# A change to a kernel

A Trainium2 kernel in raw Bass. Each change is traced through the code before it is run; then its result is given, and at the end why.

## The inputs

From the reference program:

~~~python
kernel_name = 'mk_perceiver_d2_seqx_r4_be4b20'
~~~

The reference program's inputs, by name, type and shape:

~~~text
x: float32 [1, 256, 512]
ctx_512: float32 [1, 4096, 128]
L0_xattn_Wq: float32 [512, 512]
L0_xattn_Wkv_expand: float32 [1024, 128]
L0_xattn_Wout: float32 [512, 512]
L0_attn_Wq: float32 [512, 512]
L0_attn_bq: float32 [512]
L0_attn_Wk: float32 [128, 512]
L0_attn_bk: float32 [128]
L0_attn_Wv: float32 [128, 512]
L0_attn_bv: float32 [128]
L0_attn_Wo: float32 [512, 512]
L0_attn_bo: float32 [512]
L0_attn_qn_w: float32 [32]
L0_attn_kn_w: float32 [32]
L0_attn_scale: float32 []
L0_ffn_router_w: float32 [32, 512]
L0_ffn_w_gate: float32 [32, 512, 192]
L0_ffn_w_up: float32 [32, 512, 192]
L0_ffn_w_down: float32 [32, 192, 512]
L1_xattn_Wq: float32 [2048, 512]
L1_xattn_w_kc_q: float32 [16, 128, 384]
L1_xattn_w_kc_kv: float32 [16, 128, 128]
L1_xattn_W_qr: float32 [16, 384, 64]
L1_xattn_W_kr: float32 [16, 128, 64]
L1_xattn_Wo: float32 [512, 2048]
L1_attn_W_in: float32 [512, 2320]
L1_attn_conv_w: float32 [4, 1280]
L1_attn_conv_b: float32 [1280]
L1_attn_dt_bias: float32 [16]
L1_attn_A_log: float32 [16]
L1_attn_D: float32 [16]
L1_attn_norm_scale: float32 [1024]
L1_attn_W_out: float32 [1024, 512]
L1_ffn_w_gate_up: float32 [2816, 512]
L1_ffn_w_down: float32 [512, 1408]
~~~

## The kernel

This version passes the check below. Parts that the changes do not touch are left out, as marked.

~~~python
from contextlib import ExitStack
import concourse.bass as bass
from concourse import mybir
P = 128
D = 512
KT = D // P
T = 256
NT = T // P
CD = 128
L = 4096
NH, HD = 16, 32
KVH = 4
# ... lines 13 to 20 left out
XH, XK, XQ, XR = 16, 128, 384, 64
# ... lines 22 to 24 left out
NCH = L // CH
# ... lines 26 to 38 left out
XP = XH // 2
SLOTS = 2 * NCH
# ... lines 41 to 52 left out
        self.engine, self.sem, self.n, self.base = engine, sem, 0, 0
# ... lines 54 to 59 left out
        self.sem, self.before, n = sem, {}, 0
# ... lines 61 to 65 left out
def perceiver(nc, a, out):
    ctx = ExitStack()
    with ctx:
# ... lines 69 to 72 left out
        PS = ctx.enter_context(nc.psum_tensor("PS", [P, 8, 512], F32))
# ... lines 74 to 140 left out
        qr = A("qr", [P, XP, T])
# ... lines 142 to 144 left out
        both = arena
# ... lines 146 to 152 left out
        pH, pL = (A(n, [P, 2, 4, T], F32R) for n in ("pH", "pL"))
# ... lines 154 to 176 left out
        after = A("after", [P, P]); upto = A("upto", [P, T]); gm = A("gm", [P, 3 * P])
# ... lines 178 to 219 left out
        t_done = sem("t_done"); pH_ready = sem("pH_ready"); pL_ready = sem("pL_ready"); v_done = sem("v_done")
        cT_ready = sem("cT_ready"); vX_ps = sem("vX_ps"); vX_ready = sem("vX_ready"); oX_ps = sem("oX_ps"); oX_added = sem("oX_added")
# ... lines 222 to 242 left out
        def wait(eng, s, value):
            if not (isinstance(value, int) and value <= 0):
                eng.wait_ge(s, value)
# ... lines 246 to 261 left out
        def _(sp):
# ... lines 263 to 282 left out
            def gate_up_weights(n, b):
                wait(sp, wL_ready, 2 * n - 2)
                sp.dma_start(rawG[:, b], a["wg"][n]).then_inc(raw_in[b], 16)
                sp.dma_start(rawU[:, b], a["wu"][n]).then_inc(raw_in[b], 16)
            def down_weights(n, b):
                wait(sp, d_ready, n - 1)
# ... lines 289 to 298 left out
            def token_weights(n, i, b):
                wait(sp, hw_ready, n - 1)
# ... lines 301 to 333 left out
            for n in range(XH):
# ... lines 335 to 340 left out
                if n % 2 and n >= 5 and (n - 1) // 2 < XP:
# ... lines 342 to 346 left out
            sp.wait_ge(qr_ready, XP)
# ... lines 348 to 364 left out
            for p in range(XP):
                sp.wait_ge(wint_ready, 2 * p + 1)
                if p + 1 < XP:
                    load_rows(2 * p + 1)
                store_rows(2 * p)
                if p + 2 < XP:
                    sp.wait_ge(wkrL_ready, p + 1)
                    sp.dma_start(wkr[:, p % 2], a["wkr"][p + 2]).then_inc(wkr_in, 16)
                if p + 1 == XP:
                    sp.wait_ge(sX_ps, XP * SLOTS)
# ... lines 375 to 378 left out
                if p + 1 < XP:
# ... lines 380 to 402 left out
        def _(pool):
# ... lines 404 to 435 left out
            for t in range(NT):
                for heads, w in ((slice(0, NH), 0), (slice(NH, NQK), 1)):
                    n = heads.stop - heads.start
                    even, odd = (wn[:, w, :].rearrange("p (i two) -> p i two", two=2)[:, :, e].unsqueeze(1).broadcast_to([P, n, HALF]) for e in range(2))
                    c, sn = (f[:, t, :].unsqueeze(1).broadcast_to([P, n, HALF]) for f in (cosB, sinB))
                    pool.tensor_tensor(tab[:, t, 0, heads, :, 0], even, c, ALU.mult)
                    pool.tensor_tensor(tab[:, t, 0, heads, :, 1], odd, sn, ALU.mult)
                    pool.tensor_tensor(tab[:, t, 1, heads, :, 0], even, sn, ALU.mult)
                    pool.tensor_tensor(tab[:, t, 1, heads, :, 1], odd, c, ALU.mult).then_inc(tabs_ready, 1)
# ... lines 445 to 465 left out
            def split_down(n, i, b):
                pool.wait_ge(dH_ready, n + 1)
                pool.tensor_tensor(dL[:, b].rearrange("p m n -> p (m n)"), rawD[:, b], dH[:, b].rearrange("p m n -> p (m n)").bitcast(F32),
                                   ALU.subtract).then_inc(d_ready, 1)
            def pool_pair(n, i, b):
                pool.wait_ge(hu_ready, n + 1)
                pool.wait_ge(wb_in[b], (i + 1) * 64)
                wait(pool, hL_ready, n)
# ... lines 474 to 481 left out
            pool.tensor_tensor(kvL[:], kvr[:], kvH[:].bitcast(F32), ALU.subtract).then_inc(kvL_ready, 1)
            def low_parts(p):
                pool.wait_ge(wkrH_ready, p + 1)
                pool.tensor_tensor(wkrL[:, p % 2], wkr[:, p % 2], wkrH[:, p % 2].bitcast(F32), ALU.subtract).then_inc(wkrL_ready, 1)
                pool.wait_ge(qsH_ready, p + 1)
                pool.tensor_tensor(qsL[:, p % 2], qr[:, p], qsH[:, p % 2].bitcast(F32), ALU.subtract).then_inc(qsL_ready, 1)
            def round_rows(n):
                pool.wait_ge(winv_ready, n + 1)
                if n < JOBS1:
# ... lines 491 to 493 left out
                    wait(pool, wint_stored, STORED[n])
                    pool.tensor_tensor(wint1[:], wrow1[:], row_rounding, ALU.subtract).then_inc(wint_ready, 1)
                else:
                    step(pool.tensor_scalar(wrow2[:], wrow2[:], winv[:, 0:1], ROUND, ALU.mult, ALU.add))
                    wait(pool, wint_stored, STORED[n])
                    pool.tensor_tensor(wint2[:], wrow2[:], rounding[:, 0:1].broadcast_to([P, FF]), ALU.subtract).then_inc(wint_ready, 1)
# ... lines 500 to 502 left out
            pool.wait_ge(qr_ready, XP)
            for n in range(JOBS):
                round_rows(n)
                if n % 2 == 0 and n // 2 + 2 < XP:
# ... lines 507 to 521 left out
            def pool_ssm(n, i, b):
                wait(pool, d_ps, n - 1)
# ... lines 524 to 539 left out
        def _(act):
# ... lines 541 to 571 left out
            def split_gate_up(n, i, b):
                act.wait_ge(raw_in[b], (i + 1) * 32)
                wait(act, gu_done, n - 1)
# ... lines 575 to 582 left out
            def squares(t):
                act.wait_ge(qkv_ready, t + 1)
                wait(act, msq, t)
# ... lines 586 to 607 left out
            def split_down(n, i, b):
                act.wait_ge(rawD_in[b], (i + 1) * 16)
                wait(act, down_done, n - 1)
                act.activation(dH[:, b].rearrange("p m n -> p (m n)"), rawD[:, b], ACT.Copy).then_inc(dH_ready, 1)
            def act_pair(n, i, b):
# ... lines 613 to 619 left out
                wait(act, hu_ready, n)
                act.activation(sg[:], PS[:, 3 * b:3 * b + 3, 0:T], ACT.Silu).then_inc(sg_ready, 1)
                act.wait_ge(hw_ready, n + 1)
                wait(act, down_done, n - 1)
# ... lines 624 to 639 left out
            def high_parts(p):
                act.wait_ge(wkr_in, 16 * max(p, 1))
                wait(act, key_ps, (p - 2) * NCH + NCH)
                act.activation(wkrH[:, p % 2], wkr[:, p % 2], ACT.Copy).then_inc(wkrH_ready, 1)
            def high_query(p):
                wait(act, qr_ready, p + 1)
                wait(act, sX_ps, (p - 2) * SLOTS + SLOTS)
                act.activation(qsH[:, p % 2], qr[:, p], ACT.Copy).then_inc(qsH_ready, 1)
            def high_keys(p, c):
                act.wait_ge(key_ps, p * NCH + c + 1)
                wait(act, sX_ps, (p - 1) * SLOTS + 2 * c + 2)
# ... lines 651 to 657 left out
            for n in range(XH):
                act.wait_ge(p1_done, n + 1)
                wait(act, p2_done, n - 1)
# ... lines 661 to 667 left out
            ranks_out(XP - 2)
            high_keys(0, NCH - 1)
            ranks_out(XP - 1)
# ... lines 671 to 673 left out
            def first_exps(p):
                wait(act, csum_done, p - 1)
# ... lines 676 to 679 left out
            def contexts_out(p):
                act.wait_ge(v_done, SLOTS * p + SLOTS)
# ... lines 682 to 687 left out
            for p in range(XP):
                for j in range(SLOTS):
                    act.wait_ge(t_done, SLOTS * p + j + 1)
                    wait(act, v_done, SLOTS * p + j - 1)
                    act.activation(pH[:, j % 2], PS[:, 2 + 2 * (j % 2):4 + 2 * (j % 2), :].rearrange("p k (h t) -> p (k h) t", t=T),
                                   ACT.Copy).then_inc(pH_ready, 1)
# ... lines 694 to 697 left out
                    if j % 2 and j + 1 < SLOTS and p + 1 < XP:
                        high_keys(p + 1, (j + 1) // 2)
                    if j == SLOTS - 2 and p + 2 < XP:
                        high_keys(p + 2, 0)
                    if j == 6 and p + 2 < XP:
                        high_parts(p + 2)
                        high_query(p + 2)
                    if j + 2 < SLOTS:
                        for q in range(NT):
                            exps(p, j % 2, q, j // 2 + 1)
                if p + 1 < XP:
                    first_exps(p + 1)
            contexts_out(XP - 1)
            values_out(XP - 1)
# ... lines 712 to 734 left out
            def act_ssm(n, i, b):
                act.wait_ge(d_ps, n + 1)
                wait(act, mh_ready, n - 1)
# ... lines 738 to 772 left out
        def _(dve):
# ... lines 774 to 778 left out
            def ln_apply(k, t):
                dve.wait_ge(ln_rstd, NT * k + t + 1)
                dve.tensor_scalar(xn[:, t, :], x[:, t, :], ln_mv[:, t, 0:1], ln_rs[:, t:t + 1], ALU.subtract, ALU.mult).then_inc(xn_ready, 1)
# ... lines 782 to 839 left out
            def split_gate_up(n, b):
                for j, (raw, hi, lo) in enumerate(((rawG, gH, gL), (rawU, uH, uL))):
                    dve.wait_ge(wH_ready, n * 2 + (j + 1))
                    dve.tensor_tensor(lo[b][:].rearrange("p k m n -> p (k m n)"), raw[:, b],
                                      hi[b][:].rearrange("p k m n -> p (k m n)").bitcast(F32), ALU.subtract).then_inc(wL_ready, 1)
            split_gate_up(0, 0)
            dve.wait_ge(tabs_ready, 2 * NT)
            for t in range(NT):
                dve.wait_ge(qkv_ready, t + 1)
                src = qkv[:, t, 0:NQK * HD].rearrange("p (h d) -> p h d", d=HD)
                dve.tensor_tensor(ab[:, 0], src, tabs[:, t, 0], ALU.mult).then_inc(dve_step, 1)
                step.n += 1
                dve.wait_ge(sq_ready, t + 1)
                step(dve.tensor_reduce(ms[:, t, :], sq[:], AX.X, ALU.add))
                dve.tensor_scalar(ms[:, t], ms[:, t], 1.0 / HD, RMS_EPS, ALU.mult, ALU.add).then_inc(msq, 1)
                step(dve.tensor_tensor(ab[:, 1], src, tabs[:, t, 1], ALU.mult))
                out2, ab2, bb2 = (f.rearrange("p h (i two) -> p h i two", two=2) for f in (qk[:, t], ab[:, 0], ab[:, 1]))
                dve.tensor_tensor(out2[:, :, :, 0], ab2[:, :, :, 0], ab2[:, :, :, 1], ALU.subtract).then_inc(dve_step, 1)
                dve.tensor_tensor(out2[:, :, :, 1], bb2[:, :, :, 0], bb2[:, :, :, 1], ALU.add).then_inc(dve_step, 1)
                step.n += 2
                dve.wait_ge(rms_ready, t + 1)
                step(dve.reciprocal(rms[:, t, :], rms[:, t, :]))
                dve.tensor_tensor(qk[:, t], qk[:, t], rms[:, t, :].unsqueeze(2).broadcast_to([P, NQK, HD]), ALU.mult).then_inc(qk_ready, 1)
            attention(1)
            for q in range(NT):
                residual(1, q)
                if q == NT - 1:
                    dve.sem_inc(x_done, 1)
                ln_stats(q)
            for t in range(NT):
                ln_apply(2, t)
            for t in range(NT):
                dve.wait_ge(xH_ready, t + 1)
                half = slice(t * P, (t + 1) * P)
                dve.tensor_tensor(xL[:, :, half], xnT[:, :, half], xH[:, :, half].bitcast(F32), ALU.subtract).then_inc(xL_ready, 1)
            def dve_pair(n, i, b):
                if not (isinstance(n, int) and n == PAIRS - 1):
                    split_gate_up(n + 1, 1 - b)
                dve.wait_ge(sg_ready, n + 1)
                wait(dve, hw_ready, n)
                dve.tensor_tensor(hu[:], sg[:], PS[:, 3 * b:3 * b + 3, T:2 * T], ALU.mult).then_inc(hu_ready, 1)
                dve.wait_ge(hH_ready, n + 1)
                dve.tensor_tensor(hL[:, b], hw[:], hH[:, b].bitcast(F32), ALU.subtract).then_inc(hL_ready, 1)
            dve.wait_ge(router_pe.sem, router_pe.at("logit_ps", 1))
            logits = PS[:, 6, 0:NT * NE].rearrange("p (t e) -> p t e", e=NE)
            dve.tensor_reduce(lmx[:], logits, AX.X, ALU.max, negate=True).then_inc(router_dve.sem, 1)
            dve.wait_ge(router_act.sem, router_act.at("ex_ready", 1))
            for t in range(NT):
                step(dve.max(top[:, t], ex[:, t]))
                step(dve.match_replace(rest[:, t], top[:, t], ex[:, t], 0.0))
            step(dve.tensor_tensor(rest[:], ex[:], rest[:], ALU.subtract))
            step(dve.tensor_reduce(wsum[:], rest[:], AX.X, ALU.add))
            step(dve.reciprocal(wsum[:], wsum[:]))
            step(dve.tensor_tensor(wt[:], rest[:], wsum[:].unsqueeze(2).broadcast_to([P, NT, NE]), ALU.mult))
            dve.sem_inc(router_dve.sem, 1)
            pairs(dve, dve_pair)
            dve.wait_ge(down_done, PAIRS)
            for t in range(NT):
                step(dve.tensor_tensor(x[:, t, :], x[:, t, :], PS[:, 6 + t, :], ALU.add))
            dve.sem_inc(x_done, 1)
            layer_norm(3)
            for c in range(NCH):
                dve.wait_ge(kvTH_ready, c + 1)
                dve.tensor_tensor(kvTL[:, c * CH:(c + 1) * CH], PS[:, c % 4, :], kvTH[:, c * CH:(c + 1) * CH].bitcast(F32),
                                  ALU.subtract).then_inc(kvTL_ready, 1)
            dve.wait_ge(qtab_in, 32)
            def rotated(n):
                b = n % 2
                dve.wait_ge(p2_done, n + 1)
                wait(dve, qb_ready, n)
                big = PS[:, 2 + 2 * b:4 + 2 * b, :].rearrange("p k (h t) -> p (k h) t", t=T)
                dve.tensor_tensor(qm1[:], big[:, 0:QT], cosQ[:], ALU.mult)
                dve.tensor_tensor(qm2[:, 0], big[:, 1], sinQ[:, 0], ALU.mult)
                dve.tensor_tensor(qm2[:, 1], big[:, 0], sinQ[:, 1], ALU.mult)
                dve.tensor_tensor(qm2[0:LEFT, 2], big[LEFT:P, 2], sinQ[LEFT:P, 2], ALU.mult)
                dve.tensor_tensor(qm2[LEFT:P, 2], big[0:LEFT, 2], sinQ[0:LEFT, 2], ALU.mult).then_inc(qm_ready, 1)
                dve.wait_ge(qm_ready, n + 1)
                wait(dve, p3_done, (n - 4) // 2 + 1)
                dve.tensor_tensor(qb[:, n % 4], qm1[:], qm2[:], ALU.add).then_inc(qb_ready, 1)
            def low_keys(p, c):
                dve.wait_ge(keyH_ready, p * NCH + c + 1)
                at = slice(c * CH, (c + 1) * CH)
                dve.tensor_tensor(keyL[:, at], PS[:, 7, :], keyH[:, at].bitcast(F32), ALU.subtract).then_inc(keyL_ready, 1)
            for n in range(XH):
# ... lines 924 to 933 stand in the diff
                        dve.wait_ge(sX_out, 2 * (p * SLOTS + s) + h + 1)
                        dve.tensor_reduce(nmX[:, p % 2, h, q:q + 1], cmax[:, h, q], AX.X, ALU.max, negate=True).then_inc(nm_ready, 1)
            def add_out(p, h, q, bank):
                k = 4 * p + 2 * h + q
                dve.wait_ge(oX_ps, k + 1)
                dve.wait_ge(recX_ready, p + 1)
                wait(dve, oX_added, k)
                dve.scalar_tensor_tensor(x[:, q, :], PS[:, bank, :], recX[:, p % 2, NT * h + q:NT * h + q + 1], x[:, q, :], ALU.mult, ALU.add).then_inc(oX_added, 1)
            def row_max(n, half):
                if half == 0:
                    dve.wait_ge(wrow_in, 16 * (n + 1))
                if n < JOBS1:
                    ins = dve.tensor_reduce(wmax[:, half:half + 1], wrow1[:, half], AX.X, ALU.max, apply_absolute_value=True)
                else:
                    ins = dve.tensor_reduce(wmax[:, half:half + 1], wrow2[:, half * FF // 2:(half + 1) * FF // 2], AX.X, ALU.max, apply_absolute_value=True)
                if half:
                    step(ins)
                    if n >= JOBS1:
                        step(dve.tensor_tensor(wmax[:, 0:1], wmax[:, 0:1], wmax[:, 1:2], ALU.max))
                    wait(dve, wint_stored, STORED[n])
                    dve.tensor_scalar(wscale[:], wmax[:], 1.0 / QMAX, QEPS, ALU.mult, ALU.max).then_inc(wscale_ready, 1)
                    dve.wait_ge(wscale_ready, n + 1)
                    dve.reciprocal(winv[:], wscale[:]).then_inc(winv_ready, 1)
            for s in range(SLOTS):
                scores_out(0, s)
                if s == 2:
                    low_keys(1, 0)
            for half in range(2):
                row_max(0, half)
# ... lines 963 to 976 stand in the diff
                        row_max(2 * p + 1, j // 2)
                    if p + 1 < XP and j in (12, 14):
                        row_max(2 * p + 2, (j - 12) // 2)
                    if j == SLOTS - 1 and p + 1 < XP:
                        scores_out(p + 1, SLOTS - 1)
                dve.wait_ge(exp_done, 2 * SLOTS * (p + 1))
                dve.tensor_reduce(recX[:, p % 2], csum[:, p % 2], AX.X, ALU.add).then_inc(csum_done, 1)
                dve.wait_ge(csum_done, p + 1)
                dve.reciprocal(recX[:, p % 2], recX[:, p % 2]).then_inc(recX_ready, 1)
            for h in range(2):
                for q in range(NT):
                    add_out(XP - 1, h, q, 2 * h + q)
            dve.wait_ge(oX_added, NT * XH)
            dve.sem_inc(x_done, 1)
            dve.wait_ge(wint_ready, JOBS)
            layer_norm(4)
            def row_scales(scale, inverse, src):
                step(dve.tensor_reduce(scale, src, AX.X, ALU.max, apply_absolute_value=True))
                step(dve.tensor_scalar(scale, scale, 1.0 / QMAX, QEPS, ALU.mult, ALU.max))
                step(dve.reciprocal(inverse, scale))
            def turned_weights(n, b):
                dve.wait_ge(wqT_ps, n + 1)
                dve.tensor_copy(wturned[:, 0:SH * BG * P].rearrange("p (n d) -> p n d", n=SH)[:, n], PSb[:, 4 + b, :]).then_inc(wqT_ready, 1)
            dve.wait_ge(ssm_in, 96)
            dve.wait_ge(ssm_pe.sem, ssm_pe.at("dt", 1))
            step(dve.tensor_tensor(dtv[:], PS[:, 5, 0:NT * SH].rearrange("p (t h) -> p t h", h=SH),
                                   dtb[:].unsqueeze(1).broadcast_to([P, NT, SH]), ALU.add))
            step(dve.scalar_tensor_tensor(dta[:], dtv[:], -1.0, dtv[:], ALU.mult, ALU.max))
            dve.sem_inc(ssm_dve.sem, 1)
            dve.wait_ge(ssm_act.sem, ssm_act.at("dte", 2))
            step(dve.tensor_scalar(dts[:], dte[:], 2.0, None, ALU.add))
            step(dve.reciprocal(dts[:], dts[:]))
            step(dve.tensor_tensor(dts[:], dte[:], dts[:], ALU.mult))
            step(dve.tensor_tensor(dtq[:], dts[:], dts[:], ALU.mult))
            step(dve.tensor_scalar(dtp[:], dtq[:], 1.0 / 15, 1.0 / 13, ALU.mult, ALU.add))
            for k in (11, 9, 7, 5, 3, 1):
                step(dve.tensor_tensor(dtp[:], dtp[:], dtq[:], ALU.mult))
                step(dve.tensor_scalar(dtp[:], dtp[:], 1.0 / k, None, ALU.add))
            step(dve.scalar_tensor_tensor(dtp[:], dts[:], 2.0, dtp[:], ALU.mult, ALU.mult))
            step(dve.scalar_tensor_tensor(dtv[:], dtv[:], 0.0, dtp[:], ALU.max, ALU.add))
            step(dve.scalar_tensor_tensor(av[:], dtv[:], -1.0, alog[:].unsqueeze(1).broadcast_to([P, NT, SH]), ALU.mult, ALU.mult))
            dve.sem_inc(ssm_dve.sem, 1)
            for m in range(0, CT, 2):
                for k in range(1, CONV):
                    for c in (m, m + 1):
                        if k == 1:
                            dve.wait_ge(ssm_act.sem, ssm_act.at("tap", c + 1))
                        ins = dve.scalar_tensor_tensor(cv[:, c], xp[:, c, k:k + T], cw[:, c, k:k + 1], cv[:, c], ALU.mult, ALU.add)
                        if c == m:
                            ins.then_inc(dve_step, 1)
                            step.n += 1
                    step(ins)
                dve.sem_inc(ssm_dve.sem, 2)
            dve.wait_ge(ssm_pe.sem, ssm_pe.at("g", 1))
            dve.wait_ge(ssm_consts, 2)
            step(dve.tensor_tensor(gm[:, 0:T], PS[:, 1, 0:T], upto[:], ALU.mult))
            step(dve.tensor_tensor(gm[:, T:], PS[:, 1, T:T + P], upto[:, 0:P], ALU.mult))
            for t in range(NT):
                dve.wait_ge(ssm_act.sem, ssm_act.at("xs", t + 1))
                dve.tensor_tensor(xdt[:, t].rearrange("p (h c) -> p h c", c=HP), xs[:, t].rearrange("p (h c) -> p h c", c=HP),
                                  dtv[:, t].unsqueeze(2).broadcast_to([P, SH, HP]), ALU.mult).then_inc(ssm_dve.sem, 1)
            def dve_ssm(n, i, b):
                dve.wait_ge(decay_ready, n + 1)
                wait(dve, y_ps, n - 1)
                dve.tensor_tensor(mh[:, b], decay[:, b], gm[:], ALU.mult).then_inc(mh_ready, 1)
                if not (isinstance(n, int) and n < 3):
                    turned_weights(n - 3, 1 - b)
            pairs(dve, dve_ssm, 2)
            dve.wait_ge(skip_ready, NT)
            dve.wait_ge(zs_ready, NT)
            dve.wait_ge(y_ps, SH)
            for t in range(NT):
                step(dve.tensor_tensor(y[:, t], y[:, t], PS[:, 2 * t:2 * t + 2, :].rearrange("p b n -> p (b n)"), ALU.add))
                dve.tensor_tensor(y[:, t], y[:, t], zs[:, t], ALU.mult).then_inc(late_dve.sem, 1)
            dve.wait_ge(late_act.sem, late_act.at("ss", 1))
            step(dve.tensor_scalar(ss[:], ss[:], 1.0 / DI, LN_EPS, ALU.mult, ALU.add))
            dve.sem_inc(late_dve.sem, 1)
            dve.wait_ge(yrs_ready, 1)
            dve.wait_ge(late_pe.sem, late_pe.at("yo", 1))
            for t in range(NT):
# ... lines 1057 to 1088 left out
        def _(pe):
# ... lines 1090 to 1222 left out
            def gate_up(n, i, b):
                pe.wait_ge(wL_ready, n * 2 + 2)
                wait(pe, hu_ready, n - 1)
# ... lines 1226 to 1272 left out
            def p1(n, i, b):
                pe.wait_ge(wqX_in[b], (i + 1) * 16)
                wait(pe, qh_ready, n - 1)
# ... lines 1276 to 1278 left out
            def p2(n, i, b):
                pe.wait_ge(kcq_in[b], (i + 1) * 16)
                pe.wait_ge(qh_ready, n + 1)
                wait(pe, qm_ready, n - 1)
# ... lines 1283 to 1286 left out
            def p3(m):
                pe.wait_ge(wr2_in[m % 2], (m // 2 + 1) * 32)
                pe.wait_ge(qb_ready, 2 * m + 2)
                wait(pe, qr_ready, m)
                for j in range(QT):
                    for h in range(2):
                        mm = pe.matmul(PS[XR * h:XR * h + XR, 6, (m % 2) * T:(m % 2 + 1) * T], wqr[:, 2 * (m % 2) + h, j, :], qb[:, 2 * (m % 2) + h, j, :],
                                       start=(j == 0), stop=(j == QT - 1), skip_group_check=True)
                mm.then_inc(p3_done, 1)
            def keys(p, c):
                if c == 0:
                    pe.wait_ge(wkrL_ready, p + 1)
                for j, (w, v) in enumerate(((wkrH, kvTH), (wkrH, kvTL), (wkrL, kvTH))):
                    mm = pe.matmul(PS[:, 7, :], w[:, p % 2, :], v[:, c * CH:(c + 1) * CH], start=(j == 0), stop=(j == 2))
                mm.then_inc(key_ps, 1)
            pe.wait_ge(kvTL_ready, NCH)
            p1(0, 0, 0)
            for n in range(XH):
                if n + 1 < XH:
                    p1(n + 1, (n + 1) // 2, (n + 1) % 2)
                if n % 2 and n >= 3:
                    p3((n - 3) // 2)
                p2(n, n // 2, n % 2)
                if n % 2:
                    wait(pe, keyL_ready, n // 2)
                    keys(0, n // 2)
            p3(XP - 1)
            def scores(p, s):
                c, q = s // 2, s % 2
                if s == 0:
                    pe.wait_ge(qsL_ready, p + 1)
                if q == 0:
                    pe.wait_ge(keyL_ready, p * NCH + c + 1)
                wait(pe, sX_out, 2 * (p * SLOTS + s))
                for j, (w, v) in enumerate(((qsH, keyH), (qsH, keyL), (qsL, keyH))):
                    for h in range(2):
                        rank = slice(XR * h, XR * h + XR)
                        mm = pe.matmul(PS[:, h, :], w[rank, p % 2, q * P:(q + 1) * P], v[rank, c * CH:(c + 1) * CH], start=(j == 0), stop=(j == 2),
                                       skip_group_check=True)
                mm.then_inc(sX_ps, 1)
            def turn(p, j):
                h, c = j % 2, j // 2
                wait(pe, pL_ready, SLOTS * p + j - 1)
                for q in range(NT):
                    pe.wait_ge(exp_done, 2 * SLOTS * p + (2 * q + h + 1 if c == 0 else 2 * j + q + 1))
                    for m in range(4):
                        at = (m % 2) * T + q * P
                        mm = pe.transpose(PS[:, 2 + 2 * (j % 2) + m // 2, at:at + P], sp_[:, h, q, (4 * c + m) * P:(4 * c + m + 1) * P], ident[:])
                mm.then_inc(t_done, 1)
            def weigh(p, j):
                h, c = j % 2, j // 2
                pe.wait_ge(pL_ready, SLOTS * p + j + 1)
                if c == 0:
                    wait(pe, cT_ready, p)
                for m in range(4):
                    for k, (w, v) in enumerate(((kvH, pH), (kvH, pL), (kvL, pH))):
                        mm = pe.matmul(PS[:, 6, h * T:(h + 1) * T], w[:, 4 * c + m, :], v[:, j % 2, m, :],
                                       start=(j == 0 and m == 0 and k == 0), stop=(c == NCH - 1 and m == 3 and k == 2), skip_group_check=True)
                mm.then_inc(v_done, 1)
            def values(p):
                pe.wait_ge(wo2_in, (p + 1) * 32)
                pe.wait_ge(cT_ready, p + 1)
                for h in range(2):
                    mm = pe.matmul(PS[:, 7, h * T:(h + 1) * T], kcv[:, h, :], cT[:, h, :], start=True, stop=True)
                mm.then_inc(vX_ps, 1)
            def head_out(p, h, q, bank):
                pe.matmul(PS[:, bank, :], vT[:, h, q * P:(q + 1) * P], woX[:, h, :], start=True, stop=True).then_inc(oX_ps, 1)
            for s in range(SLOTS):
                scores(0, s)
                if s == 1:
                    wait(pe, keyL_ready, NCH)
                    keys(1, 0)
            for p in range(XP):
                more = p + 1 < XP
                for j in range(SLOTS):
                    turn(p, j)
                    if j and more:
                        scores(p + 1, j - 1)
                    if p and j == 2:
                        if more:
                            pe.wait_ge(keyL_ready, (p + 1) * NCH + 2)
                        values(p - 1)
                    if p and j in (4, 6, 8, 10):
                        pe.wait_ge(vX_ready, p)
                        if more:
                            pe.wait_ge(keyL_ready, (p + 1) * NCH + j // 2 + 1)
                        head_out(p - 1, (j - 4) // 4, (j - 4) // 2 % 2, 7)
                    if j % 2 and j + 1 < SLOTS and more:
                        pe.wait_ge(keyL_ready, (p + 1) * NCH + (j + 1) // 2)
                        if p:
                            pe.wait_ge(vX_ready, p - (j < 3))
                            wait(pe, oX_added, 4 * (p - 1) + min(max((j - 3) // 2, 0), 4))
                        keys(p + 1, (j + 1) // 2)
                    if j:
                        weigh(p, j - 1)
                    if j == SLOTS - 2 and p + 2 < XP:
                        pe.wait_ge(keyL_ready, (p + 2) * NCH)
                        keys(p + 2, 0)
                    if j == SLOTS - 1 and more:
                        scores(p + 1, SLOTS - 1)
                weigh(p, SLOTS - 1)
            values(XP - 1)
            pe.wait_ge(vX_ready, XP)
            for h in range(2):
                for q in range(NT):
                    head_out(XP - 1, h, q, 2 * h + q)
            stay_awake(14, 7)
            for t in range(NT):
                turn_tile(4, t, 4)
            pe.wait_ge(xnT_ready, 5 * NT)
            pe.wait_ge(win_in, 32)
            for t in range(NT):
                for kt in range(KT):
                    mm = pe.matmul(PS[:, 5, t * SH:(t + 1) * SH], xnT[:, kt, t * P:(t + 1) * P], win[:, kt, DI + XBC:DIN], start=(kt == 0), stop=(kt == KT - 1))
            mm.then_inc(ssm_pe.sem, 1)
            for m in range(CT):
                for kt in range(KT):
                    mm = pe.matmul(PS[:, m // 2, (m % 2) * T:(m % 2 + 1) * T], win[:, kt, DI + m * P:DI + (m + 1) * P], xnT[:, kt, :],
                                   start=(kt == 0), stop=(kt == KT - 1))
                if m % 2:
                    mm.then_inc(ssm_pe.sem, 1)
            for t in range(NT):
                if t:
                    pe.wait_ge(xp_ready, 2)
                for half in range(2):
                    for kt in range(KT):
                        mm = pe.matmul(PS[:, (6 if t == 0 else 0) + half, :], xnT[:, kt, t * P:(t + 1) * P], win[:, kt, half * 512:(half + 1) * 512],
                                       start=(kt == 0), stop=(kt == KT - 1))
                mm.then_inc(ssm_pe.sem, 1)
            pe.wait_ge(xp_ready, CT // 2)
            pe.wait_ge(ssm_act.sem, ssm_act.at("silu", IT))
            pe.wait_ge(ssm_dve.sem, ssm_dve.at("a", 1))
            for t in range(NT):
                for m in range(IT):
                    mm = pe.transpose(PS[:, 2 + 2 * t + m // 4, (m % 4) * P:(m % 4 + 1) * P], act_[:, m, t * P:(t + 1) * P], ident[:])
                mm.then_inc(ssm_pe.sem, 1)
            pe.wait_ge(zs_ready, NT)
            stay_awake(8, 7)
            pe.wait_ge(ssm_act.sem, ssm_act.at("silu", CT))
            pe.matmul(PS[:, 1, 0:T], act_[:, IT, 0:P], act_[:, IT + 1, :], start=True, stop=True)
            pe.matmul(PS[:, 1, T:T + P], act_[:, IT, P:T], act_[:, IT + 1, P:T], start=True, stop=True).then_inc(ssm_pe.sem, 1)
            pe.wait_ge(ssm_consts, 2)
            Y = PS[:, 0:4, :].rearrange("p (l b) (h c) -> p l (b h) c", l=NT, c=HP)
            xdth = xdt[:].rearrange("p t (h c) -> p t h c", c=HP)
            def log_decay(n, i, b):
                pe.wait_ge(ua_ready, n + 1)
                wait(pe, decay_ready, n - 1)
                pe.matmul(PS[:, 6 + b, 0:T], ua[:, b, 0, :], upto[:], start=True, stop=False)
                pe.matmul(PS[:, 6 + b, P:T], ua[:, b, 2, :], upto[:, 0:P], start=False, stop=True)
                pe.matmul(PS[:, 6 + b, T:T + P], ua[:, b, 1, :], upto[:, 0:P], start=True, stop=True).then_inc(d_ps, 1)
            def ssm_out(n, i, b):
                pe.wait_ge(mh_ready, n + 1)
                pe.matmul(Y[:, 0, n, :], mh[:, b, 0:P], xdth[:, 0, n, :], start=True, stop=True)
                pe.matmul(Y[:, 1, n, :], mh[:, b, P:T], xdth[:, 0, n, :], start=True, stop=False)
                pe.matmul(Y[:, 1, n, :], mh[:, b, T:], xdth[:, 1, n, :], start=False, stop=True).then_inc(y_ps, 1)
            def pe_ssm(n, i, b):
                if not (isinstance(n, int) and n == SH - 1):
                    log_decay(n + 1, i + b, 1 - b)
                ssm_out(n, i, b)
                if isinstance(n, int) and n == 2:
                    pe.wait_ge(wblk_in, 64)
                if not (isinstance(n, int) and n < 2):
                    turn_blocks(n - 2, groups[:, n - 2], b, BG)
            groups = wblk[:, 0:SH * BG].rearrange("p (n e) d -> p n e d", n=SH)
            def turn_blocks(n, src, b, count, ready=None):
                wait(pe, wqT_ready, n - 1 if ready is None else ready)
                for m in range(count):
# ... lines 1454 to 1519 left out
def layouts(i):
# ... lines 1521 to 1541 left out
    return {
# ... lines 1543 to 1550 left out
        "wkr": c(i["L1_xattn_W_kr"].reshape(XP, 2, CD, XR).transpose(0, 2, 1, 3).reshape(XP, CD, 2 * XR)), "kcv": c(i["L1_xattn_w_kc_kv"].transpose(0, 2, 1)),
# ... lines 1552 to 1573 left out
~~~

## The check

Each version is built for the chip and then run in the instruction-level simulator with its race detector on. The run must end, and the outputs must be finite and agree with the reference within bounds. A version can fail by a data race, a semaphore race, a deadlock, NaN or inf, wrong values, a read of memory that it has not written, or a refusal by the build. The simulator fills memory that was never written with NaN and refuses most reads of bytes that still belong to an earlier tile.

## Change 1, to the kernel above

~~~diff
--- before.py
+++ after.py
@@ -924,10 +924,10 @@
                 rotated(n)
                 if n % 2:
                     low_keys(0, n // 2)
-            def scores_out(p, s):
+            def scores_out(p, s, heads=range(2)):
                 c, q = s // 2, s % 2
                 dve.wait_ge(sX_ps, p * SLOTS + s + 1)
-                for h in range(2):
+                for h in heads:
                     dve.tensor_scalar(sp_[:, h, q, c * CH:(c + 1) * CH], PS[:, h, :], 1.0, None, ALU.mult, ALU.max,
                                       accum_out=cmax[:, h, q, c:c + 1]).then_inc(sX_out, 1)
                     if c == NCH - 1:
@@ -963,14 +963,16 @@
             for p in range(XP):
                 for j in range(SLOTS):
                     if j and p + 1 < XP:
-                        scores_out(p + 1, j - 1)
+                        scores_out(p + 1, j - 1, (0,))
+                    dve.wait_ge(pH_ready, SLOTS * p + j + 1)
+                    dve.tensor_tensor(pL[:, j % 2], PS[:, 2 + 2 * (j % 2):4 + 2 * (j % 2), :].rearrange("p k (h t) -> p (k h) t", t=T),
+                                      pH[:, j % 2].bitcast(F32), ALU.subtract).then_inc(pL_ready, 1)
+                    if j and p + 1 < XP:
+                        scores_out(p + 1, j - 1, (1,))
                     if p and j in (4, 6, 8, 10):
                         add_out(p - 1, (j - 4) // 4, (j - 4) // 2 % 2, 7)
                     if j % 2 and j + 1 < SLOTS and p + 1 < XP:
                         low_keys(p + 1, (j + 1) // 2)
-                    dve.wait_ge(pH_ready, SLOTS * p + j + 1)
-                    dve.tensor_tensor(pL[:, j % 2], PS[:, 2 + 2 * (j % 2):4 + 2 * (j % 2), :].rearrange("p k (h t) -> p (k h) t", t=T),
-                                      pH[:, j % 2].bitcast(F32), ALU.subtract).then_inc(pL_ready, 1)
                     if j == SLOTS - 2 and p + 2 < XP:
                         low_keys(p + 2, 0)
                     if p + 1 < XP and j in (0, 2):
~~~

### Trace

1. Hunks in order.
 - `scores_out(p, s, heads=range(2))`: a new parameter, and `for h in heads`. It touches PS banks 0 and 1, `sp_`, `cmax`, `nmX`, `sX_out` and `nm_ready`.
 - Main loop: `scores_out(p + 1, j - 1, (0,))` comes first, then the `pL` subtract (banks 2-3 or 4-5, `pH_ready`, `pL_ready`), then the `(1,)` half.
 - `add_out` (bank 7, `x`, `oX_added`) and `low_keys` (bank 7, `keyL`, `keyL_ready`) now follow the subtract instead of preceding it.

2. Counts on `sX_out`. Each slot still adds two, head 0 then head 1. The inner wait `2 * (p * SLOTS + s) + h + 1` asks for one more with h=0 and two more with h=1, so each is met by its own increment. PE's `wait(pe, sX_out, 2 * (p * SLOTS + s))` needs both heads of the previous slot. The calls `scores_out(0, s)` and `scores_out(p + 1, SLOTS - 1)` use the default. This closes.

3. Can the later head-1 write of `sp_` hit live data? XH=16 gives XP=8; the printed j values and 512-wide banks fit NCH=8, SLOTS=16. At j=1, s=0 writes chunk 0, q=0, both heads. The old data is read by `turn(p,0)` and `turn(p,1)`. PE issues `turn(p, j)` before `scores(p + 1, j - 1)`, and the Trainium skill's TensorE page says matmuls complete in program order, so `sX_ps` covers both turns. At j=15, s=14 is chunk 7, read by turns 14 and 15; it closes likewise.

4. Is there a cycle? The subtract at j waits for `pH_ready`, hence for `t_done` of j and `v_done` up to weigh j-2.
 - PE iteration j-1 may need `keyL_ready` or `oX_added`. At j'=5, `keys` needs `keyL_ready` (p+1)*8+3, from `low_keys(p+1,2)` at DVE j=3, and `oX_added` 4(p-1)+1, from `add_out` at j=4.
 - `add_out` at j=4 needs `head_out` of PE j=4, which follows `turn(p,4)` and needs `keyL_ready` (p+1)*8+3, again from j=3.
 - At j'=11 the `oX_added` need is 4, met at DVE j=10.
 Each need points to an earlier DVE iteration. Lines 694-697 of ACT are left out; the printed lines show no cycle.

5. `pL` itself: parity j % 2 and its banks are unchanged. `turn(p, j)` waits for `pL_ready` SLOTS*p+j-1, so subtract j-2 has read the banks. This closes.

6. Which orders did the old position of `add_out` provide? Bank 7 holds `head_out(p - 1, (j - 4) // 4, (j - 4) // 2 % 2, 7)` at j = 4, 6, 8, 10. Does PE wait for the DVE read before overwriting the bank?
 For p=1..6, `keys` at j=5 sits under `more` and executes `wait(pe, oX_added, 4 * (p - 1) + min(max((j - 3) // 2, 0), 4))`, value 4(p-1)+1. The following `head_out` at j=6 is therefore after the first read. Closed for these p.

7. For p=7, `more` is false: neither the `keys` block nor the `keyL_ready` wait runs. Between `head_out` at j=4 and at j=6 PE executes:
 - `weigh(7,3)`: `pL_ready` 116;
 - `turn(7,5)`: `pL_ready` 116 and `exp_done`;
 - `weigh(7,4)`: `pL_ready` 117;
 - `turn(7,6)`: `pL_ready` 117 and `exp_done`;
 - `pe.wait_ge(vX_ready, 7)`, already met at j=4.
 The value 117 is reached by the subtract of j=4 (index 16*7+4).
 Before the change `add_out` of j=4 stood in front of that subtract in the DVE queue, so its increment stood behind the read. Now `add_out` of j=4 comes after it, and 117 says nothing about it.

8. Might another wait close it? The subtract of j=5 follows that `add_out`, but gives 118, which is first needed by `weigh(7,5)`, issued after `head_out` of j=6. `exp_done` for `turn(7,6)` comes from `exps(7,0,q,3)` after ACT's `pH` of j=4; its body is left out, and no printed line ties it to `oX_added`. `scores` is not called at p=7. `wait(dve, oX_added, k)` holds DVE only. So PE's write of bank 7 and DVE's read of `PS[:, bank, :]` are unordered. The same holds for j=8 against 6 and j=10 against 8.

9. After the loop, `values(XP - 1)` writes bank 7 behind `weigh(7,15)` and subtract 15, which follows `add_out` of j=10. Closed.

10. Weighing: counts and progress hold. The lost order on bank 7 in the last pass is a structural fault on the printed lines. In time the read will probably finish first, since a whole weigh and turn lie between, so values may be right; but a detector that looks for ordering should report a PSUM race between `add_out` and the next `head_out`. Forecast: a data race.

Verdict before the run: it fails with a data race (chance of passing: 10 in 100).

### Result

The version failed with a data race.

~~~text
PsumBankConflict: PSUM bank conflict (core 0): PE WRITE(PS) and the earlier DVE READ(PS) both use PSUM bank 7, partitions 0-31, and nothing orders them: the earlier instruction is DVE instruction #894 and engine PE is only synchronized with DVE instructions through #893.
Prior Instruction I-4003 : DVE TensorScalarPtr wait:S[oX_added]>=24 out=[dt.float32@x_set:[[1024, 128], [1, 512]]] in=[dt.float32@PS_set+3584:[[4096, 128], [1, 512]], dt.float32@recX_set:[[8, 128], [1, 1]], dt.float32@x_set:[[1024, 128], [1, 512]]] op0=AluOpType.mult reverse0=False op1=AluOpType.add reverse1=False apply_transpose=False is_tensor_scalar_addr=False is_scalar_tensor_tensor=True is_tensor_tensor_scan=False negate_second_output=False  update:S[oX_added]++1
Current Instruction I-10106 :  PE Matmult wait:S[vX_ready]>=7 out=[dt.float32@PS_set+3584:[[4096, 128], [1, 512]]] in=[dt.float32@woX_set:[[1024, 128], [1, 512]], dt.float32@xnT_set+640:[[1024, 128], [1, 128]]] start_tensor_calc=True stop_tensor_calc=True tile_size=(128, 128) tile_position=(0, 0)  update:S[oX_ps]++1
~~~

## Trying a fix

Step 7 found this. DVE #894 waits `oX_added` >= 24, so it is `add_out(6, 0, 0, 7)` at p=7, j=4. The matmul waiting `vX_ready` >= 7 is the next `head_out`, at j=6. PE knows DVE through #893, the subtract giving `pL_ready` 117. PE needs a wait on `oX_added` before each later `head_out`.

~~~diff
--- before.py
+++ after.py
@@ -1371,4 +1371,5 @@
                     if p and j in (4, 6, 8, 10):
                         pe.wait_ge(vX_ready, p)
+                        wait(pe, oX_added, 4 * (p - 1) + (j - 4) // 2)
                         if more:
                             pe.wait_ge(keyL_ready, (p + 1) * NCH + j // 2 + 1)
~~~

At p=7 the waits ask for 24, 25, 26 and 27, so each `head_out` follows the preceding read of bank 7. Each value comes from an `add_out` whose `head_out` and subtract do not depend on the waiting one, so no cycle appears. For p=1 to 6 the `keys` waits already reach these values. The next increment needs the following `oX_ps`, hence is ordered after the wait. Left-out ACT lines are the remaining risk. Chance of passing: 91 in 100.

The patched version passed the check.

The run confirms that the added waits order PE behind the bank 7 reads; the patched version was not run on a chip. It cures the fault and keeps the change whole. In the last pass PE gives up running ahead of `add_out` at `j` = 6, 8 and 10. The wait at `j` = 4, and those of `p` = 1 to 6, ask for counts that `keys` has already awaited. The printed lines show no other place to mend.

## Why change 1 failed

The deciding rule comes from the message: two engines' accesses to the same 32-partition quadrant of one PSUM bank need an order. Before the change `add_out` stood in front of the subtract in DVE's queue, so `pL_ready` also covered its read. The Trainium skill's PSUM page says the chip neither arbitrates nor stalls, and an overlap gives `PSUM_COLLISION` and bad data. The hazard is real; whether these two overlap on a chip is not run.

The trace in hindsight. The forecast was right. Step 7 decided it: its counts 116, 116, 117, 117 recount correctly. Step 6's value 4(p-1)+1 and step 8's 118 recount too.

Step 4 left ACT's lines 694-697 open, and step 8 left the body of `exps` open. The failing run settles the latter: nothing there ordered PE after the read. The patched run ended, so in the simulator the left-out ACT lines close no cycle. The pairs 8 against 6 and 10 against 8 follow from the code, but the message names only the pair 6 against 4, and the patched version adds a wait for all three together. Step 10's remark that the read will probably finish first is a guess, not run.

To carry over. When a PSUM read moves past the instruction whose semaphore increment PE waits for, look for another wait that covers the read before PE rewrites the bank, and check the last pass, where a guard such as `more` drops waits.
